# A change to a kernel

A Trainium2 kernel in raw Bass. Each change is traced through the code before it is run; then its result is given, and at the end why.

## The inputs

From the reference program:

~~~python
kernel_name = 'mk_macaron_d1_jaxref_r8_848dd0'
~~~

The reference program's inputs, by name, type and shape:

~~~text
L0_attn_x: float32 [8, 256, 128]
L0_attn_Wq: float32 [128, 128]
L0_attn_bq: float32 [128]
L0_attn_Wk: float32 [128, 32]
L0_attn_bk: float32 [32]
L0_attn_Wv: float32 [128, 32]
L0_attn_bv: float32 [32]
L0_attn_Wo: float32 [128, 128]
L0_attn_bo: float32 [128]
L0_ffn_Wqkv: float32 [6, 128, 3072]
L0_ffn_q_scale: float32 [6, 64]
L0_ffn_k_scale: float32 [6, 64]
L0_ffn_Wo: float32 [6, 1024, 128]
L0_ffn_ln_g: float32 [6, 128]
L0_ffn_ln_b: float32 [6, 128]
L0_ffn_W1: float32 [6, 128, 682]
L0_ffn_b1: float32 [6, 682]
L0_ffn_W2: float32 [6, 341, 128]
L0_ffn_b2: float32 [6, 128]
~~~

## The kernel

This version passes the check below. Parts that the changes do not touch are left out, as marked.

~~~python
from contextlib import ExitStack
import numpy as np
# ... lines 3 to 8 stand in the diff
AX_X = mybir.AxisListType.X
P = 128
DIM = 128
DEPTH = 6
HEADS = 16
DIM_HEAD = 64
HALF = DIM_HEAD // 2
WINDOW = 32
INNER = HEADS * DIM_HEAD
DIM_INNER = int(DIM * 4 * 2 / 3)
QK_SCALE = 8.0
M_HEADS = 16
M_GROUPS = 4
M_DIM = DIM // M_HEADS
M_REP = M_HEADS // M_GROUPS
# ... lines 24 to 30 stand in the diff
BAND = P + WINDOW
KPAD = T + WINDOW
CHUNK = 512
CHUNKS = TOKENS // CHUNK
SEQ_PER_CHUNK = CHUNK // T
FFN_ROWS = [128, 128, DIM_INNER - 256]
FFN_BLOCKS = len(FFN_ROWS)
MASKED = -1.0e30
LN_EPS = 1e-5
INV_NORM_MAX = 1e12
SQ_SCALE = 2.0**16
ACT_SET = "natural_log_exp_and_others"
LN2 = 0.6931471805599453
M_CHUNK_HEADS = 4
M_CHUNKS = M_HEADS // M_CHUNK_HEADS
def rotary_constants():
    f = np.float32
    half = np.arange(0, DIM_HEAD, 2, dtype=f)
    inv_freq = f(1.0) / np.power(f(10000.0), half / f(DIM_HEAD))
    t = np.arange(T, dtype=f)
    angle = (t[:, None] * inv_freq[None, :]).astype(f)
    base = ((half + f(0.4 * DIM_HEAD)) / f(1.4 * DIM_HEAD)).astype(f)
# ... lines 53 to 62 stand in the diff
    k = np.arange(KEYS)[None, None, :]
    seen = (k >= a) & (k <= a + WINDOW) & ((window > 0) | (k >= WINDOW))
    return np.where(seen, 0.0, MASKED).astype(np.float32)
def middle_rotary():
# ... lines 67 to 70 left out
    cos, sin = np.cos(angle)[:, d // 2].T, np.sin(angle)[:, d // 2].T
    return np.ascontiguousarray(np.stack([cos, np.where(d % 2 == 0, -1.0, 1.0)[:, None] * sin], 1).astype(f))
def constants():
# ... lines 74 to 91 stand in the diff
    const_dram = {n: nc.inline_tensor(v, name="const_" + n).ap() for n, v in values.items()}
    with ExitStack() as ctx:
        def sb(name, shape, dt=F32):
            return ctx.enter_context(nc.sbuf_tensor(name, shape, dt))
        def sem(name):
            return ctx.enter_context(nc.semaphore(name))
        ps_pair = [ctx.enter_context(nc.psum_tensor(f"ps_pair{i}", [P, 2, 512], F32)) for i in range(4)]
        bank = [ps_pair[i // 2][:, i % 2, :] for i in range(8)]
# ... lines 100 to 106 stand in the diff
        eps_col = sb("eps_col", [P, 1])
        rnorm_col = sb("rnorm_col", [P, 1])
        xT = sb("xT", [P, TOKENS + T])
        baseT = sb("baseT", [P, TOKENS])
# ... lines 111 to 133 stand in the diff
        prec = sb("prec", [P, 2 * GH])
        band = sb("band", [P, 2 * GH, BAND])
        bandT = sb("bandT", [P, GH, P + WINDOW + P])
        vals = sb("vals", [P, 4, 2, GH * DIM_HEAD])
# ... lines 138 to 145 stand in the diff
        m_bo = sb("m_bo", [P, 1])
# ... lines 147 to 174 stand in the diff
            "m_turned", "m_tsaved", "m_pv", "m_osaved", "m_oturned", "m_otsaved", "m_y", "m_x", "m_prepared",
        )}
        ln_sems = {f: {n: sem(f"{f}_{n}") for n in ("copied", "centred", "squared", "var", "logged", "rstd", "scaled", "normed")}
# ... lines 178 to 217 left out
        def ln_vector(dve, q, base, dst, affine, done=None):
# ... lines 219 to 230 left out
        block = ctx.enter_context(nc.Block())
        @block.sync
        def _(sp):
# ... lines 234 to 236 left out
            sp.dma_start(normed[:, :].rearrange("p (n d) -> p n d", d=DIM), x_in).then_inc(s["x_loaded"], 16)
            def load_layer(layer, done, final):
                wqkv_l = io["wqkv"][bass.ds(layer, 1), :, :].rearrange("l p n -> p (l n)")
                wo_l = io["L0_ffn_Wo"][bass.ds(layer, 1), :, :].rearrange("l (c p) n -> p (l c) n", p=P)
# ... lines 241 to 251 stand in the diff
                if final is not None:
                    sp.wait_ge(s["f_x"], final)
                sp.dma_start(w1[:, :], w1_l).then_inc(s["w_ffn_loaded"], 16)
                sp.dma_start(w2[:, 0:2, :], w2_l[0:2 * P, :].rearrange("(c p) n -> p c n", p=P)).then_inc(s["w_ffn_loaded"], 16)
                sp.dma_start(w2[0:FFN_ROWS[2], 2, :], w2_l[2 * P:DIM_INNER, :]).then_inc(s["w_ffn_loaded"], 16)
# ... lines 257 to 271 left out
            sp.wait_ge(s["out_kept"], 4)
            sp.dma_start(out.rearrange("b (h p) d -> p (b h) d", p=P),
                         normed[:, :].rearrange("p (n d) -> p n d", d=DIM)).then_inc(s["out_stored"], 16)
# ... lines 275 to 321 stand in the diff
                flat = band[:, :, :].rearrange("p i k -> p (i k)")
                for h in range(GH):
# ... lines 324 to 340 stand in the diff
                            to = bank[6][odd * 64:(odd + 1) * 64, pair * T:(pair + 1) * T]
                            v = vals[:, slot, hf, h * DIM_HEAD:(h + 1) * DIM_HEAD]
                            if hf == 0:
                                mm = pe.matmul(to[:, 0:BAND], v, bandT[:, h, 0:BAND], start=True, stop=False, skip_group_check=True)
# ... lines 345 to 352 stand in the diff
            def feed_forward(C0):
                q = ln_sems["ln_ffn"]
# ... lines 355 to 368 left out
                def down(c, first_x):
# ... lines 370 to 374 left out
                    for m, rows in enumerate(FFN_ROWS):
                        mm = pe.matmul(bank[c % 2], w2[0:rows, m, :], f_h[0:rows, c % 2, m, :], start=(m == 0), stop=(m == FFN_BLOCKS - 1))
                    mm.then_inc(s["f_y"], 1)
                return up, down
            def layer_body(stack, layer):
                S0 = stack * DEPTH * STEPS + layer * STEPS
                U0 = stack * DEPTH * (B + 1) + layer * (B + 1)
# ... lines 382 to 394 stand in the diff
                for c in range(CHUNKS + 1):
                    if c < CHUNKS:
# ... lines 397 to 422 stand in the diff
                for i in range(4):
                    t = c * 4 + i
                    mm = pe.transpose(bank[4 + c][:, i * P:(i + 1) * P], normed[:, t * P:(t + 1) * P], ident[:, :])
                mm.then_inc(s["x_turned"], 1)
# ... lines 427 to 506 left out
            for c in range(CHUNKS):
                pe.wait_ge(s["out_summed"], CHUNKS + c + 1)
                for i in range(4):
                    t = c * 4 + i
                    mm = pe.transpose(bank[4 + c][:, i * P:(i + 1) * P], baseT[:, t * P:(t + 1) * P], ident[:, :])
                mm.then_inc(s["out_turned"], 1)
# ... lines 513 to 564 stand in the diff
                for g in range(GROUPS):
                    step(S0, Y0, 0, g, True, False)
# ... lines 567 to 573 stand in the diff
                for c in range(CHUNKS):
                    for m, rows in enumerate(FFN_ROWS):
                        act.wait_ge(s["f_gate"], (C0 + c) * FFN_BLOCKS + m + 1)
                        if c >= 1:
                            act.wait_ge(s["f_mixed"], (C0 + c - 1) * FFN_BLOCKS + m + 1)
                        nc.scalar.activation(f_gelu[0:rows, m, :], bank[2 + m][0:rows, :], ACT.Gelu,
                                             bias=b1[0:rows, 1, m:m + 1]).then_inc(s["f_gelued"], 1)
# ... lines 581 to 619 left out
                layer_body(1, layer)
        @block.vector
# ... lines 622 to 687 stand in the diff
                    at = slice(c * CHUNK, (c + 1) * CHUNK)
                    nc.vector.tensor_copy(shifted[0:64, at], xT[0:64, at])
                    nc.vector.tensor_copy(shifted[64:P, at].rearrange("p (b t) -> p b t", t=T)[:, :, 1:T],
                                          xT[64:P, at].rearrange("p (b t) -> p b t", t=T)[:, :, 0:T - 1]).then_inc(q["copied"], 1)
                dve.wait_ge(s["w_ffn_loaded"], G0 * 64 + 64)
# ... lines 693 to 708 left out
            def add_half(stack):
                dve.wait_ge(s["f_x"], chunks_before(stack, DEPTH))
                for c in range(CHUNKS):
                    at = slice(c * CHUNK, (c + 1) * CHUNK)
                    nc.vector.scalar_tensor_tensor(out=baseT[:, at], in0=xT[:, at], scalar=0.5, in1=baseT[:, at],
                                                   op0=ALU.mult, op1=ALU.add).then_inc(s["out_summed"], 1)
            dve.wait_ge(s["consts_loaded"], 16 * len(values))
            nc.vector.tensor_copy(ident_bf[:, :], ident[:, :])
            nc.vector.tensor_copy(mask_bf[:, :, :].rearrange("p f k -> p (f k)"), cst["mask"][:, :])
            nc.vector.tensor_copy(causal_bf[:, :], cst["causal"][:, :])
            nc.vector.memset(eps_col[:, :], LN_EPS)
# ... lines 720 to 726 stand in the diff
            dve.wait_ge(s["consts_ready"], 1)
            for c in range(CHUNKS):
                dve.wait_ge(s["x_turned"], c + 1)
                nc.vector.tensor_copy(baseT[:, c * CHUNK:(c + 1) * CHUNK], bank[4 + c]).then_inc(s["x_kept"], 1)
# ... lines 731 to 756 left out
            def mid_unit(u):
# ... lines 758 to 798 left out
                at = baseT[:, bass.ds(u * T, T)]
                nc.vector.scalar_tensor_tensor(out=at, in0=bank[1][:, T:2 * T], scalar=m_bo[:, 0:1], in1=at,
                                               op0=ALU.add, op1=ALU.add).then_inc(s["m_x"], 1)
# ... lines 802 to 808 stand in the diff
            add_half(1)
            for c in range(CHUNKS):
                dve.wait_ge(s["out_turned"], c + 1)
# ... lines 812 to 851 stand in the diff
def ln_vector_plain(dve, nc, q, bank, f_rstd, dst, done):
    for c in range(CHUNKS):
        dve.wait_ge(q["rstd"], c + 1)
        nc.vector.tensor_tensor(dst[:, c * CHUNK:(c + 1) * CHUNK], bank[c % 2], f_rstd[:, c % 2, :], ALU.mult).then_inc(q["scaled"], 1)
        dve.wait_ge(q["scaled"], c + 1)
        dve.sem_inc(done, 1)
_AS_THEY_ARE = ["L0_attn_x", "L0_attn_Wq", "L0_attn_bq", "L0_attn_Wk", "L0_attn_bk", "L0_attn_Wv", "L0_attn_bv", "L0_attn_Wo",
                "L0_attn_bo", "L0_ffn_Wo", "L0_ffn_W1", "L0_ffn_W2"]
# ... lines 860 to 869 stand in the diff
        for m, rows in enumerate(FFN_ROWS):
            o = part * DIM_INNER + m * P
# ... lines 872 to 874 left out
def kernel(**inputs):
# ... lines 876 to 878 left out
    arrays, io = {}, {}
    for name, a in laid_out(inputs).items():
        arrays[f"in_{name}"] = a
        io[name] = nc.dram_tensor(f"in_{name}", a.shape, mybir.dt.from_np(a.dtype), kind="ExternalInput").ap()
# ... lines 883 to 886 left out
~~~

## The check

Each version is built for the chip and then run in the instruction-level simulator with its race detector on. The run must end, and the outputs must be finite and agree with the reference within bounds. A version can fail by a data race, a semaphore race, a deadlock, NaN or inf, wrong values, a read of memory that it has not written, or a refusal by the build. The simulator fills memory that was never written with NaN and refuses most reads of bytes that still belong to an earlier tile.

## Change 1, to the kernel above

~~~diff
--- before.py
+++ after.py
@@ -3,6 +3,7 @@
 import concourse.bass as bass
 from concourse import mybir
 F32 = mybir.dt.float32
+F32R = mybir.dt.float32r
 BF16 = mybir.dt.bfloat16
 ALU = mybir.AluOpType
 ACT = mybir.ActivationFunctionType
@@ -24,7 +25,10 @@
 B = 8
 T = 256
 TOKENS = B * T
-GH = P // HALF
+TILES = T // P
+GH = 4
+PAIRS = GH * DIM_HEAD // P
+GCOLS = GH * DIM_HEAD
 GROUPS = HEADS // GH
 STEPS = B * GROUPS
 KEYS = 2 * WINDOW
@@ -53,10 +57,11 @@
     power = ((t - f(T // 2)) / f(WINDOW // 2)).astype(f)
     scale = np.power(base[None, :], power[:, None]).astype(f)
     cos, sin = np.cos(angle), np.sin(angle)
-    cq, sq = cos * scale * f(QK_SCALE), sin * scale * f(QK_SCALE)
-    ck, sk = cos * (f(1.0) / scale), sin * (f(1.0) / scale)
-    rows = np.stack([cq, sq, -sq, ck, sk, -sk]).transpose(2, 0, 1)
-    return np.ascontiguousarray(np.tile(rows, (GH, 1, 1)).astype(f))
+    for_qk = (scale * f(QK_SCALE), f(1.0) / scale)
+    own = np.stack([np.concatenate([cos * s, cos * s], 1) for s in for_qk], 1)
+    partner = np.stack([np.concatenate([-sin * s, sin * s], 1) for s in for_qk], 1)
+    rows = np.stack([own, partner], 1).reshape(TILES, P, 2, 2, DIM_HEAD).transpose(1, 2, 0, 3, 4)
+    return np.ascontiguousarray(rows.astype(f))
 def window_mask():
     a = np.arange(P)[:, None, None] % WINDOW
     window = np.arange(2)[None, :, None] * (P // WINDOW) + np.arange(P)[:, None, None] // WINDOW
@@ -74,18 +79,18 @@
     f = np.float32
     own_head = (np.arange(P)[:, None] // M_DIM == np.arange(M_HEADS)[None, :]).astype(f)
     causal = np.where(np.arange(P)[None, :] <= np.arange(P)[:, None], 0.0, MASKED).astype(f)
-    block = (np.arange(P)[:, None] // HALF == np.arange(P)[None, :] // HALF).astype(f)
     return {
         "identity": np.eye(P, dtype=f),
         "centre": (np.eye(P) - 1.0 / P).astype(f),
         "average": np.full((P, P), 1.0 / P, f),
-        "same_head": block,
         "rotary": rotary_constants().reshape(P, -1),
         "mask": window_mask().reshape(P, -1),
         "m_rotary": middle_rotary().reshape(P, -1),
         "own_head": own_head,
         "causal": causal,
     }
+def stages(g, first, last):
+    return [(not first or g >= k) and (not last or g < k) for k in range(4)]
 def build_macaron(nc, io):
     out = io["out"]
     values = constants()
@@ -100,7 +105,7 @@
         m_out = bank[0].rearrange("p (a n) -> p a n", a=2)[:, :, 0:M_HEADS * (M_DIM + 1)].rearrange("p a (h d) -> p a h d", d=M_DIM + 1)
         cst = {n: sb("c_" + n, list(v.shape)) for n, v in values.items()}
         ident = cst["identity"]
-        rot = cst["rotary"][:, :].rearrange("p (r t) -> p r t", r=6)
+        rot = cst["rotary"][:, :].rearrange("p (r a n) -> p r a n", r=2, a=TILES)
         ident_bf = sb("ident_bf", [P, P], BF16)
         mask_bf = sb("mask_bf", [P, 2, KEYS], BF16)
         causal_bf = sb("causal_bf", [P, P], BF16)
@@ -111,23 +116,27 @@
         shifted = sb("shifted", [P, TOKENS])
         normed = sb("normed", [P, TOKENS])
         wqkv = sb("wqkv", [P, 3 * INNER])
+        w_hi = sb("w_hi", [P, 3 * INNER], F32R)
+        w_lo = sb("w_lo", [P, 3 * INNER], F32R)
         wo = sb("wo", [P, INNER // P, DIM])
         w1 = sb("w1", [P, 2 * DIM_INNER])
         w2 = sb("w2", [P, FFN_BLOCKS, DIM])
         ffn_cols = sb("ffn_cols", [P, 3 + 2 * FFN_BLOCKS])
         b1 = ffn_cols[:, 3:].rearrange("p (a m) -> p a m", a=2)
-        qk_cols = sb("qk_cols", [P, 4])
-        xs = sb("xs", [P, T])
-        tab_a = sb("tab_a", [P, 2, 2, T])
-        tab_b = sb("tab_b", [P, 2, 2, T])
-        squares = sb("squares", [P, 2, 2, T])
-        sqsum = sb("sqsum", [P, 2, T])
-        rot_a = sb("rot_a", [P, 2, 2, T])
-        rot_b = sb("rot_b", [P, 2, 2, T])
-        rotated = sb("rotated", [P, 2, 2, T])
-        rnorm = sb("rnorm", [P, 2, T])
-        qfin = sb("qfin", [P, 2, T])
-        kblock = sb("kblock", [P, 2, GH, KPAD])
+        qk_rows = sb("qk_rows", [P, 2, 2 * DIM_HEAD])
+        xs_hi = sb("xs_hi", [P, T], F32R)
+        xs_lo = sb("xs_lo", [P, T], F32R)
+        tab_a = sb("tab_a", [P, TILES, 2 * DIM_HEAD])
+        tab_b = sb("tab_b", [P, TILES, 2 * DIM_HEAD])
+        squares = sb("squares", [P, TILES * 2 * GCOLS])
+        rot_a = sb("rot_a", [P, TILES * 2 * GCOLS])
+        rot_b = sb("rot_b", [P, TILES * 2 * GCOLS])
+        rotated = sb("rotated", [P, TILES * 2 * GCOLS])
+        qk_norm = sb("qk_norm", [P, TILES * 2 * GCOLS])
+        sqsum = sb("sqsum", [P, TILES * 2 * GH])
+        rnorm = sb("rnorm", [P, TILES * 2 * GH])
+        qfin = sb("qfin", [P, PAIRS, T])
+        kblock = sb("kblock", [P, PAIRS, 2, KPAD])
         nmax = sb("nmax", [P, 2 * GH])
         probs = sb("probs", [P, 2 * GH, KEYS])
         psum_row = sb("psum_row", [P, 2 * GH])
@@ -138,8 +147,9 @@
         outT = sb("outT", [P, INNER // P, T])
         f_sq = sb("f_sq", [P, 2, CHUNK])
         f_rstd = sb("f_rstd", [P, 2, CHUNK])
-        f_gelu = sb("f_gelu", [P, FFN_BLOCKS, CHUNK])
-        f_h = sb("f_h", [P, 2, FFN_BLOCKS, CHUNK])
+        f_mid = sb("f_mid", [P, 3 * FFN_BLOCKS * CHUNK])
+        f_gelu = f_mid[:, 0:FFN_BLOCKS * CHUNK].rearrange("p (m n) -> p m n", m=FFN_BLOCKS)
+        f_h = f_mid[:, FFN_BLOCKS * CHUNK:].rearrange("p (c m n) -> p c m n", c=2, m=FFN_BLOCKS)
         m_w = sb("m_w", [P, 4, P])
         m_wk = sb("m_wk", [P, 2 * M_GROUPS * M_DIM])
         m_wo = sb("m_wo", [P, DIM])
@@ -147,28 +157,27 @@
         m_brow = sb("m_brow", [1, 4, P])
         m_bin = sb("m_bin", [1, P + 2 * M_GROUPS * M_DIM])
         ones_row = sb("ones_row", [1, T])
-        m_h = xs
-        m_rot = rot_a[:, :, :, :].rearrange("p a b t -> p (a b t)")
+        m_h = sb("m_h", [P, T])
+        m_rot = rot_a[:, :]
         m_rope = sb("m_rope", [P, 2, T])
-        m_kz = kblock[:, :, :, :].rearrange("p a b t -> p (a b t)")
-        m_kblock = sb("m_kblock", [P, M_HEADS, T])
+        m_kblock = f_mid[:, 0:M_HEADS * T].rearrange("p (h t) -> p h t", h=M_HEADS)
         m_v = sb("m_v", [P, 2, M_GROUPS, M_DIM + 1])
         m_bcol = sb("m_bcol", [P, 4])
         m_nmax = sb("m_nmax", [P, M_CHUNK_HEADS])
         m_rec = sb("m_rec", [P, 2 * M_HEADS])
-        m_e = [x[:, :, :, :].rearrange("p a b t -> p (a b) t") for x in (rot_b, squares)]
-        m_pT = rotated[:, :, :, :].rearrange("p a b t -> p (a b t)").rearrange("p (k h q) -> p k h q", k=2, h=M_CHUNK_HEADS)
+        m_e = [x[:, :].rearrange("p (h t) -> p h t", h=M_CHUNK_HEADS) for x in (rot_b, squares)]
+        m_pT = rotated[:, :].rearrange("p (k h q) -> p k h q", k=2, h=M_CHUNK_HEADS)
         m_o = sb("m_o", [P, 2, DIM])
         m_oT = sb("m_oT", [P, T])
         s = {n: sem(n) for n in (
             "consts_loaded", "x_loaded", "consts_ready", "m_loaded",
             "w_qkv_loaded", "w_o_loaded", "w_scale_loaded", "w_ffn_loaded",
             "x_turned", "x_kept", "out_summed", "out_turned", "out_kept", "out_stored",
-            "xs_ready", "tables_ready",
-            "qk_ready", "v_ready", "s_ready", "pt_ready", "ss_ready", "pv_ready", "y_ready",
-            "squared", "v_saved", "exped", "pt_saved", "ss_logged", "rnorm_ready", "out_saved",
-            "rotated_parts", "x_updated", "max_ready", "shifted_scores", "sum_ready", "prec_ready", "qk_final",
-            "sqsum_ready", "rotated_ready", "band_ready",
+            "w_rounded", "w_split", "xs_ready", "xs_split", "tables_ready",
+            "qk_ready", "v_ready", "qk_turned", "s_ready", "pt_ready", "pv_ready", "y_ready",
+            "squared", "v_saved", "qk_kept", "exped", "pt_saved", "sqsum_logged", "rnorm_ready", "out_saved",
+            "rotated_parts", "sqsum_ready", "qk_normed", "x_updated", "max_ready", "shifted_scores", "sum_ready", "prec_ready",
+            "rotated_ready", "band_ready",
             "f_gate", "f_a", "f_gelued", "f_mixed", "f_y", "f_x",
             "m_copied", "m_qk", "m_parts", "m_roped", "m_kblocked", "m_vdone", "m_vsaved",
             "m_bturned", "m_bsaved", "m_scores", "m_maxed", "m_shifted", "m_exped", "m_recd",
@@ -241,11 +250,11 @@
                 w1_l = io["L0_ffn_W1"][bass.ds(layer, 1), :, :].rearrange("l p n -> p (l n)")
                 w2_l = io["L0_ffn_W2"][bass.ds(layer, 1), :, :].rearrange("l k n -> (l k) n")
                 if done is not None:
-                    sp.wait_ge(s["v_ready"], done * STEPS)
+                    sp.wait_ge(s["w_split"], done * GROUPS)
                 sp.dma_start(wqkv[:, :], wqkv_l).then_inc(s["w_qkv_loaded"], 16)
                 if done is not None:
                     sp.wait_ge(s["tables_ready"], done)
-                sp.dma_start(qk_cols[:, :], io["qk_cols"][bass.ds(layer, 1), :, :].rearrange("l p n -> p (l n)")).then_inc(s["w_scale_loaded"], 16)
+                sp.dma_start(qk_rows[:, :, :], io["qk_rows"][bass.ds(layer, 1), :, :, :].rearrange("l p a n -> p (l a) n")).then_inc(s["w_scale_loaded"], 16)
                 if done is not None:
                     sp.wait_ge(s["y_ready"], done * B)
                 sp.dma_start(wo[:, :, :], wo_l).then_inc(s["w_o_loaded"], 16)
@@ -275,47 +284,60 @@
             sp.wait_ge(s["out_stored"], 16)
         @block.tensor
         def _(pe):
-            def proj_qk(S0, g, peeled):
-                if not (peeled and g == 0):
-                    pe.wait_ge(s["rotated_parts"], S0 + g)
+            def split_product(to, tile, cols):
+                at = slice(tile * P, (tile + 1) * P)
+                pe.matmul(to, xs_hi[:, at], w_hi[:, cols], start=True, stop=False)
+                pe.matmul(to, xs_hi[:, at], w_lo[:, cols], start=False, stop=False)
+                return pe.matmul(to, xs_lo[:, at], w_hi[:, cols], start=False, stop=True)
+            def proj_qk(N, g, first):
+                if not (first and g == 0):
+                    pe.wait_ge(s["rotated_parts"], N)
+                for tile in range(TILES):
+                    mm = split_product(bank[tile], tile, slice(g * 3 * GCOLS, g * 3 * GCOLS + 2 * GCOLS))
+                mm.then_inc(s["qk_ready"], 1)
+            def proj_v(N, g, first):
+                if not first or g >= 3:
+                    pe.wait_ge(s["out_saved"], N - 2)
+                elif g >= 1:
+                    pe.wait_ge(s["v_saved"], N)
+                for tile in range(TILES):
+                    mm = split_product(bank[6][:, tile * GCOLS:(tile + 1) * GCOLS], tile,
+                                       slice(g * 3 * GCOLS + 2 * GCOLS, (g + 1) * 3 * GCOLS))
+                mm.then_inc(s["v_ready"], 1)
+            def turn_qk(N, g, first, pair):
+                if pair == 0:
+                    pe.wait_ge(s["qk_normed"], N)
+                if not (first and g == 1 and pair == 0):
+                    pe.wait_ge(s["qk_kept"], 2 * (N - 1) + pair)
                 for i in range(2):
-                    for p in range(2):
-                        at = i * INNER + (2 * g + p) * P
-                        mm = pe.matmul(bank[i][:, p * T:(p + 1) * T],
-                                       wqkv[:, at:at + P], xs[:, :],
-                                       start=True, stop=True)
-                mm.then_inc(s["qk_ready"], 1)
-            def proj_v(S0, g, peeled):
-                if not (peeled and g < 3):
-                    pe.wait_ge(s["out_saved"], S0 + g - 2)
-                elif g >= 1:
-                    pe.wait_ge(s["v_saved"], S0 + g)
-                w = wqkv[:, 2 * INNER + g * GH * DIM_HEAD:2 * INNER + (g + 1) * GH * DIM_HEAD]
+                    for tile in range(TILES):
+                        at = ((tile * 2 + i) * PAIRS + pair) * P
+                        mm = pe.transpose(bank[2][:, (i * TILES + tile) * P:(i * TILES + tile + 1) * P], qk_norm[:, at:at + P], ident[:, :])
+                mm.then_inc(s["qk_turned"], 1)
+            def scores(N, g, first, pair):
+                pe.wait_ge(s["qk_kept"], 2 * (N - 1) + pair + 1)
+                if pair == 0:
+                    if not (first and g == 1):
+                        pe.wait_ge(s["shifted_scores"], N - 1)
+                    pe.matmul(bank[3].rearrange("p (f h k) -> p f h k", f=2, h=GH), ident_bf[:, :],
+                              mask_bf[:, :, :].unsqueeze(2).broadcast_to((P, 2, GH, KEYS)), start=True, stop=False,
+                              skip_group_check=True)
                 for hf in range(2):
-                    mm = pe.matmul(bank[6][:, hf * 256:(hf + 1) * 256], xs[:, hf * P:(hf + 1) * P], w, start=True, stop=True)
-                mm.then_inc(s["v_ready"], 1)
-            def scores(S0, g, n):
-                pe.wait_ge(s["qk_final"], S0 + g)
-                if n is None or n >= 2:
-                    pe.wait_ge(s["shifted_scores"], S0 + g - 1)
-                pe.matmul(bank[3].rearrange("p (f h k) -> p f h k", f=2, h=GH), ident_bf[:, :],
-                          mask_bf[:, :, :].unsqueeze(2).broadcast_to((P, 2, GH, KEYS)), start=True, stop=False,
-                          skip_group_check=True)
-                for hf in range(2):
-                    for p in range(2):
-                        for j in range(P // WINDOW):
-                            w = hf * (P // WINDOW) + j
-                            mm = pe.matmul(bank[3][j * WINDOW:(j + 1) * WINDOW, hf * 256:(hf + 1) * 256],
-                                           qfin[:, p, w * WINDOW:(w + 1) * WINDOW],
-                                           kblock[:, p, :, w * WINDOW:w * WINDOW + KEYS],
-                                           start=False, stop=(p == 1), skip_group_check=True)
-                mm.then_inc(s["s_ready"], 1)
-            def turn_probs(S0, U0, g, n, after_y):
-                pe.wait_ge(s["band_ready"], S0 + g - 1)
-                if n is None or n >= 3:
-                    pe.wait_ge(s["pt_saved"], S0 + g - 2)
-                if after_y:
-                    pe.wait_ge(s["x_updated"], U0)
+                    for j in range(P // WINDOW):
+                        w = hf * (P // WINDOW) + j
+                        at = (hf * GH + 2 * pair) * KEYS
+                        mm = pe.matmul(bank[3][j * WINDOW:(j + 1) * WINDOW, at:at + 2 * KEYS],
+                                       qfin[:, pair, w * WINDOW:(w + 1) * WINDOW],
+                                       kblock[:, pair, :, w * WINDOW:w * WINDOW + KEYS],
+                                       start=False, stop=True, skip_group_check=True)
+                if pair == PAIRS - 1:
+                    mm.then_inc(s["s_ready"], 1)
+            def turn_probs(N, Y0, g, first):
+                pe.wait_ge(s["band_ready"], N - 1)
+                if not (first and g == 2):
+                    pe.wait_ge(s["pt_saved"], N - 2)
+                if not first and g == 3:
+                    pe.wait_ge(s["x_updated"], Y0)
                 for h in range(GH):
                     pe.transpose(bank[4][:, h * P:(h + 1) * P], band[:, h, WINDOW:BAND], ident[:, :])
                     pe.transpose(bank[5][:, h * P:(h + 1) * P], band[:, GH + h, WINDOW:BAND], ident[:, :])
@@ -324,17 +346,11 @@
                     at = (GH + h) * BAND + WINDOW - P
                     mm = pe.transpose(bank[7][:, h * WINDOW:(h + 1) * WINDOW], flat[0:WINDOW, at:at + P], ident[0:WINDOW, 0:WINDOW])
                 mm.then_inc(s["pt_ready"], 1)
-            def norms(S0, g, peeled):
-                pe.wait_ge(s["sqsum_ready"], S0 + g + 1)
-                if not (peeled and g == 0):
-                    pe.wait_ge(s["ss_logged"], S0 + g)
-                pe.matmul(bank[2], cst["same_head"][:, :], sqsum[:, :, :].rearrange("p a t -> p (a t)"),
-                          start=True, stop=True).then_inc(s["ss_ready"], 1)
-            def attend(S0, g, n, cur):
-                pe.wait_ge(s["pt_saved"], S0 + g - 1)
-                pe.wait_ge(s["v_saved"], S0 + g + 1 if cur else S0 + g - 1)
-                slot = (g - 2) % 4
-                for pair in range(GH // 2):
+            def attend(N, g, values):
+                pe.wait_ge(s["pt_saved"], N - 2)
+                pe.wait_ge(s["v_saved"], values)
+                slot = (g - 3) % 4
+                for pair in range(PAIRS):
                     for hf in range(2):
                         for odd in range(2):
                             h = 2 * pair + odd
@@ -345,8 +361,9 @@
                             else:
                                 mm = pe.matmul(to[:, P:T], v, bandT[:, h, BAND:BAND + P], start=False, stop=True, skip_group_check=True)
                 mm.then_inc(s["pv_ready"], 1)
-            def project_out(S0, g):
-                pe.wait_ge(s["out_saved"], S0 + g - 2)
+            def project_out(N):
+                pe.wait_ge(s["out_saved"], N - 3)
+                pe.wait_ge(s["pt_saved"], N - 2)
                 for c in range(INNER // P):
                     mm = pe.matmul(bank[7][:, T:2 * T], wo[:, c, :], outT[:, c, :], start=(c == 0), stop=(c == INNER // P - 1))
                 mm.then_inc(s["y_ready"], 1)
@@ -382,13 +399,12 @@
                 Y0 = stack * DEPTH * B + layer * B
                 C0 = stack * DEPTH * CHUNKS + layer * CHUNKS
                 G0 = stack * DEPTH + layer
-                pe.wait_ge(s["w_qkv_loaded"], G0 * 16 + 16)
                 pe.wait_ge(s["f_x"], chunks_before(stack, layer))
                 pe.wait_ge(s["w_o_loaded"], G0 * 16 + 16)
-                attn_unit(S0, U0, Y0, True, False)
+                attn_unit(S0, U0, Y0, G0, True, False)
                 with pe.Fori(1, B) as u:
-                    attn_unit(S0 + u * GROUPS, U0 + u, Y0 + u, False, False)
-                attn_unit(S0 + B * GROUPS, U0 + B, Y0 + B, False, True)
+                    attn_unit(S0 + u * GROUPS, U0 + u, Y0 + u, G0, False, False)
+                attn_unit(S0 + B * GROUPS, U0 + B, Y0 + B, G0, False, True)
                 pe.wait_ge(s["w_ffn_loaded"], G0 * 64 + 64)
                 up, down = feed_forward(C0)
                 X0 = chunks_before(stack, layer)
@@ -397,26 +413,30 @@
                         up(c)
                     if c >= 1:
                         down(c - 1, X0)
-            def attn_unit(S0, U0, Y0, first, last):
+            def attn_unit(S0, U0, Y0, G0, first, last):
                 for g in range(GROUPS):
-                    has1 = (not first or g >= 1) and not (last and g >= 1)
-                    has2 = (not first or g >= 2) and not (last and g >= 2)
-                    n = g if first else None
-                    if not last:
+                    N = S0 + g
+                    stage = stages(g, first, last)
+                    if stage[0]:
                         if g == 0:
-                            pe.wait_ge(s["xs_ready"], U0 + 1)
-                        proj_qk(S0, g, first)
-                        proj_v(S0, g, first)
-                    if not first and g == 2:
-                        project_out(S0, g)
-                    if has1:
-                        scores(S0, g, n)
-                    if has2:
-                        turn_probs(S0, Y0, g, n, not first and g == 2)
-                    if not last:
-                        norms(S0, g, first)
-                    if has2:
-                        attend(S0, g, n, not last)
+                            pe.wait_ge(s["xs_split"], U0 + 1)
+                        if first:
+                            pe.wait_ge(s["w_split"], G0 * GROUPS + g + 1)
+                        proj_qk(N, g, first)
+                    if not first and g == 3:
+                        project_out(N)
+                    if stage[3]:
+                        attend(N, g, S0 if last else N)
+                    if stage[1]:
+                        turn_qk(N, g, first, 0)
+                    if stage[0]:
+                        proj_v(N, g, first)
+                    if stage[1]:
+                        scores(N, g, first, 0)
+                        turn_qk(N, g, first, 1)
+                        scores(N, g, first, 1)
+                    if stage[2]:
+                        turn_probs(N, Y0, g, first)
             pe.wait_ge(s["consts_loaded"], 16 * len(values))
             pe.wait_ge(s["x_loaded"], 16)
             for c in range(CHUNKS):
@@ -513,52 +533,68 @@
         @block.scalar
         def _(act):
             def copy_shifted(u):
-                nc.scalar.copy(xs[0:64, :], xT[0:64, bass.ds(u * T, T)])
-                nc.scalar.copy(xs[64:P, 1:T], xT[64:P, bass.ds(u * T, T - 1)]).then_inc(s["xs_ready"], 1)
+                nc.scalar.copy(xs_hi[0:64, :], xT[0:64, bass.ds(u * T, T)])
+                nc.scalar.copy(xs_hi[64:P, 1:T], xT[64:P, bass.ds(u * T, T - 1)]).then_inc(s["xs_ready"], 1)
+            def keep_qk(N, g, first, pair):
+                act.wait_ge(s["qk_turned"], 2 * (N - 1) + pair + 1)
+                if pair == 0 and not (first and g == 1):
+                    act.wait_ge(s["s_ready"], N - 1)
+                nc.scalar.copy(qfin[:, pair, :], bank[2][:, 0:T])
+                nc.scalar.copy(kblock[0:64, pair, 0, WINDOW:KPAD], bank[2][0:64, T:2 * T])
+                nc.scalar.copy(kblock[64:P, pair, 1, WINDOW:KPAD], bank[2][64:P, T:2 * T]).then_inc(s["qk_kept"], 1)
             def step(S0, Y0, u, g, first, last):
-                has1 = (not first or g >= 1) and not (last and g >= 1)
-                has2 = (not first or g >= 2) and not (last and g >= 2)
-                if not last:
-                    act.wait_ge(s["qk_ready"], S0 + g + 1)
+                N = S0 + g
+                stage = stages(g, first, last)
+                if stage[0]:
+                    act.wait_ge(s["qk_ready"], N + 1)
                     if not (first and g == 0):
-                        act.wait_ge(s["sqsum_ready"], S0 + g)
-                    nc.scalar.activation(squares[:, :, :, :].rearrange("p a b t -> p a (b t)"), ps_pair[0][:, :, :],
+                        act.wait_ge(s["sqsum_ready"], N)
+                    nc.scalar.activation(squares[:, :].rearrange("p (a n) -> p a n", a=TILES), ps_pair[0][:, :, :],
                                          ACT.Square).then_inc(s["squared"], 1)
-                    act.wait_ge(s["v_ready"], S0 + g + 1)
+                if stage[3]:
+                    act.wait_ge(s["pv_ready"], N - 2)
+                    if not first and g == 3:
+                        act.wait_ge(s["y_ready"], Y0)
+                    gp = (g - 3) % GROUPS
+                    nc.scalar.copy(outT[:, 2 * gp:2 * gp + 2, :].rearrange("p a t -> p (a t)"), bank[6]).then_inc(s["out_saved"], 1)
+                if stage[1]:
+                    keep_qk(N, g, first, 0)
+                if stage[0]:
+                    act.wait_ge(s["v_ready"], N + 1)
                     if not first:
-                        act.wait_ge(s["pv_ready"], S0 + g - 3)
+                        act.wait_ge(s["pv_ready"], N - 3)
                     nc.scalar.copy(vals[:, g, :, :].rearrange("p a n -> p (a n)"), bank[6]).then_inc(s["v_saved"], 1)
                     if g == GROUPS - 1:
                         copy_shifted(u + 1)
-                if has1:
-                    act.wait_ge(s["shifted_scores"], S0 + g)
+                if stage[1]:
+                    keep_qk(N, g, first, 1)
+                if stage[0]:
+                    act.wait_ge(s["sqsum_ready"], N + 1)
+                    if not (first and g == 0):
+                        act.wait_ge(s["qk_normed"], N)
+                    nc.scalar.activation(rnorm[:, :], sqsum[:, :], ACT.Ln, scale=SQ_SCALE).then_inc(s["sqsum_logged"], 1)
+                    act.wait_ge(s["sqsum_logged"], N + 1)
+                    nc.scalar.activation(rnorm[:, :], rnorm[:, :], ACT.Exp, scale=-0.5,
+                                         bias=rnorm_col[:, 0:1]).then_inc(s["rnorm_ready"], 1)
+                if stage[1]:
+                    act.wait_ge(s["shifted_scores"], N)
                     nc.scalar.activation(probs[:, :, :], probs[:, :, :], ACT.Exp).then_inc(s["exped"], 1)
-                if has2:
-                    act.wait_ge(s["pt_ready"], S0 + g - 1)
-                    if not first or g >= 3:
-                        act.wait_ge(s["pv_ready"], S0 + g - 2)
+                if stage[2]:
+                    act.wait_ge(s["pt_ready"], N - 1)
+                    if not (first and g == 2):
+                        act.wait_ge(s["pv_ready"], N - 2)
                     nc.scalar.copy(bandT[:, :, 0:P], bank[4].rearrange("p (h q) -> p h q", h=GH))
                     nc.scalar.copy(bandT[:, :, BAND:BAND + P], bank[5].rearrange("p (h q) -> p h q", h=GH))
                     nc.scalar.copy(bandT[:, :, P:BAND], bank[7][:, 0:P].rearrange("p (h q) -> p h q", h=GH)).then_inc(s["pt_saved"], 1)
-                if not last:
-                    act.wait_ge(s["ss_ready"], S0 + g + 1)
-                    if not (first and g == 0):
-                        act.wait_ge(s["qk_final"], S0 + g)
-                    nc.scalar.activation(rnorm[:, :, :].rearrange("p a t -> p (a t)"), bank[2], ACT.Ln, scale=SQ_SCALE).then_inc(s["ss_logged"], 1)
-                    act.wait_ge(s["ss_logged"], S0 + g + 1)
-                    nc.scalar.activation(rnorm[:, :, :], rnorm[:, :, :], ACT.Exp, scale=-0.5,
-                                         bias=rnorm_col[:, 0:1]).then_inc(s["rnorm_ready"], 1)
-                if has2:
-                    act.wait_ge(s["pv_ready"], S0 + g - 1)
-                    if not first and g == 2:
-                        act.wait_ge(s["y_ready"], Y0)
-                    gp = (g - 2) % GROUPS
-                    nc.scalar.copy(outT[:, 2 * gp:2 * gp + 2, :].rearrange("p a t -> p (a t)"), bank[6]).then_inc(s["out_saved"], 1)
             def layer_body(stack, layer):
                 S0 = stack * DEPTH * STEPS + layer * STEPS
                 Y0 = stack * DEPTH * B + layer * B
                 C0 = stack * DEPTH * CHUNKS + layer * CHUNKS
                 G0 = stack * DEPTH + layer
+                act.wait_ge(s["w_qkv_loaded"], G0 * 16 + 16)
+                for g in range(GROUPS):
+                    cols = slice(g * 3 * GCOLS, (g + 1) * 3 * GCOLS)
+                    nc.scalar.copy(w_hi[:, cols], wqkv[:, cols]).then_inc(s["w_rounded"], 1)
                 nc.scalar.preload_act_table_set(ACT_SET)
                 act.wait_ge(s["f_x"], chunks_before(stack, layer))
                 copy_shifted(0)
@@ -567,7 +603,7 @@
                 with act.Fori(1, B) as u:
                     for g in range(GROUPS):
                         step(S0 + u * GROUPS, Y0 + u, u, g, False, False)
-                for g in range(2):
+                for g in range(GROUPS):
                     step(S0 + B * GROUPS, Y0 + B, B, g, False, True)
                 ln_scalar(act, ln_sems["ln_ffn"], C0)
                 act.wait_ge(s["w_ffn_loaded"], G0 * 64 + 64)
@@ -622,66 +658,83 @@
         def _(dve):
             def tables(G0):
                 dve.wait_ge(s["w_scale_loaded"], G0 * 16 + 16)
-                for i in range(2):
-                    for p in range(2):
-                        c = qk_cols[:, 2 * i + p:2 * i + p + 1]
-                        nc.vector.tensor_scalar(tab_a[:, i, p, :], rot[:, 3 * i, :], c, None, ALU.mult)
-                        last = nc.vector.tensor_scalar(tab_b[:, i, p, :], rot[:, 3 * i + 1 + p, :], c, None, ALU.mult)
+                for n, tab in enumerate((tab_a, tab_b)):
+                    last = nc.vector.tensor_tensor(tab[:, :, :], rot[:, n, :, :], qk_rows[:, n:n + 1, :].broadcast_to((P, TILES, 2 * DIM_HEAD)), ALU.mult)
                 last.then_inc(s["tables_ready"], 1)
                 dve.wait_ge(s["tables_ready"], G0 + 1)
-            def step(S0, Y0, u, g, first, last):
-                has1 = (not first or g >= 1) and not (last and g >= 1)
-                if not last:
-                    dve.wait_ge(s["squared"], S0 + g + 1)
+            def split_shifted(U0, u):
+                dve.wait_ge(s["xs_ready"], U0 + 1)
+                nc.vector.tensor_tensor(xs_lo[0:64, :], xT[0:64, bass.ds(u * T, T)], xs_hi[0:64, :].bitcast(F32), ALU.subtract)
+                nc.vector.tensor_tensor(xs_lo[64:P, 1:T], xT[64:P, bass.ds(u * T, T - 1)], xs_hi[64:P, 1:T].bitcast(F32),
+                                        ALU.subtract).then_inc(s["xs_split"], 1)
+            heads = "p (n h d) -> p n h d"
+            def step(S0, U0, Y0, u, g, first, last):
+                N = S0 + g
+                stage = stages(g, first, last)
+                if stage[2]:
+                    dve.wait_ge(s["exped"], N - 1)
+                    nc.vector.tensor_reduce(psum_row[:, :], probs[:, :, :], AX_X, ALU.add).then_inc(s["sum_ready"], 1)
+                    dve.wait_ge(s["sum_ready"], N - 1)
+                    if not (first and g == 2):
+                        dve.wait_ge(s["band_ready"], N - 2)
+                    nc.vector.reciprocal(prec[:, :], psum_row[:, :]).then_inc(s["prec_ready"], 1)
+                if stage[1]:
+                    dve.wait_ge(s["rotated_ready"], N)
+                    dve.wait_ge(s["rnorm_ready"], N)
+                    if not (first and g == 1):
+                        dve.wait_ge(s["qk_turned"], 2 * (N - 1))
+                    by_head = "p (n d) -> p n d"
+                    nc.vector.scalar_tensor_tensor(out=qk_norm[:, :].rearrange(by_head, d=DIM_HEAD),
+                                                   in0=rnorm[:, :].unsqueeze(2).broadcast_to((P, TILES * 2 * GH, DIM_HEAD)), scalar=INV_NORM_MAX,
+                                                   in1=rotated[:, :].rearrange(by_head, d=DIM_HEAD),
+                                                   op0=ALU.min, op1=ALU.mult).then_inc(s["qk_normed"], 1)
+                if stage[0]:
+                    dve.wait_ge(s["squared"], N + 1)
                     if not (first and g == 0):
-                        dve.wait_ge(s["rotated_ready"], S0 + g)
-                    qk = ps_pair[0][:, :, :].rearrange("p a n -> p (a n)")
-                    nc.vector.tensor_tensor(rot_a[:, :, :, :].rearrange("p a b t -> p (a b t)"), qk,
-                                            tab_a[:, :, :, :].rearrange("p a b t -> p (a b t)"), ALU.mult)
-                    nc.vector.tensor_tensor(rot_b[:, :, :, :].rearrange("p a b t -> p (a b t)"), qk,
-                                            tab_b[:, :, :, :].rearrange("p a b t -> p (a b t)"), ALU.mult).then_inc(s["rotated_parts"], 1)
-                if not first and g == 2:
+                        dve.wait_ge(s["rotated_ready"], N)
+                    qk = ps_pair[0][:, :, :].rearrange("p a n -> p (a n)").rearrange(heads, h=GH, d=DIM_HEAD)
+                    a4, b4 = (r[:, :].rearrange(heads, h=GH, d=DIM_HEAD) for r in (rot_a, rot_b))
+                    ta, tb = (r[:, :, :].rearrange("p a (i d) -> p (a i) d", d=DIM_HEAD).unsqueeze(2) for r in (tab_a, tab_b))
+                    nc.vector.tensor_tensor(a4, qk, ta.broadcast_to((P, TILES * 2, GH, DIM_HEAD)), ALU.mult)
+                    for half in range(2):
+                        own, partner = (slice(x * HALF, (x + 1) * HALF) for x in (half, 1 - half))
+                        part = nc.vector.tensor_tensor(b4[:, :, :, own], qk[:, :, :, partner],
+                                                       tb[:, :, :, own].broadcast_to((P, TILES * 2, GH, HALF)), ALU.mult)
+                    part.then_inc(s["rotated_parts"], 1)
+                    if not (first and g == 0):
+                        dve.wait_ge(s["sqsum_logged"], N)
+                    nc.vector.tensor_reduce(sqsum[:, :], squares[:, :].rearrange("p (n d) -> p n d", d=DIM_HEAD), AX_X,
+                                            ALU.add).then_inc(s["sqsum_ready"], 1)
+                if not first and g == 3:
                     dve.wait_ge(s["y_ready"], Y0)
                     at = xT[:, bass.ds((u - 1) * T, T)]
                     nc.vector.tensor_tensor(at, bank[7][:, T:2 * T], at, ALU.add).then_inc(s["x_updated"], 1)
-                if has1:
-                    dve.wait_ge(s["s_ready"], S0 + g)
+                if stage[0] and g == 3:
+                    split_shifted(U0 + 1, u + 1)
+                if stage[1]:
+                    dve.wait_ge(s["s_ready"], N)
                     sc = bank[3].rearrange("p (i k) -> p i k", k=KEYS)
                     nc.vector.tensor_reduce(nmax[:, :], sc, AX_X, ALU.max, negate=True).then_inc(s["max_ready"], 1)
-                    dve.wait_ge(s["max_ready"], S0 + g)
-                    if not first or g >= 2:
-                        dve.wait_ge(s["band_ready"], S0 + g - 1)
+                    dve.wait_ge(s["max_ready"], N)
+                    if not (first and g == 1):
+                        dve.wait_ge(s["band_ready"], N - 1)
                     nc.vector.tensor_tensor(probs[:, :, :], sc, nmax[:, :].unsqueeze(2).broadcast_to((P, 2 * GH, KEYS)),
                                             ALU.add).then_inc(s["shifted_scores"], 1)
-                    dve.wait_ge(s["exped"], S0 + g)
-                    nc.vector.tensor_reduce(psum_row[:, :], probs[:, :, :], AX_X, ALU.add).then_inc(s["sum_ready"], 1)
-                    dve.wait_ge(s["sum_ready"], S0 + g)
-                    nc.vector.reciprocal(prec[:, :], psum_row[:, :]).then_inc(s["prec_ready"], 1)
-                if not last:
-                    dve.wait_ge(s["rotated_ready"], S0 + g + 1)
-                    dve.wait_ge(s["rnorm_ready"], S0 + g + 1)
-                    if not (first and g == 0):
-                        dve.wait_ge(s["s_ready"], S0 + g)
-                    nc.vector.scalar_tensor_tensor(out=qfin[:, :, :], in0=rnorm[:, 0:1, :].broadcast_to((P, 2, T)), scalar=INV_NORM_MAX,
-                                                   in1=rotated[:, 0, :, :], op0=ALU.min, op1=ALU.mult)
-                    for j in range(GH):
-                        r = slice(j * HALF, (j + 1) * HALF)
-                        fin = nc.vector.scalar_tensor_tensor(out=kblock[r, :, j, WINDOW:KPAD], in0=rnorm[r, 1:2, :].broadcast_to((HALF, 2, T)),
-                                                             scalar=INV_NORM_MAX, in1=rotated[r, 1, :, :], op0=ALU.min, op1=ALU.mult)
-                    fin.then_inc(s["qk_final"], 1)
             def layer_body(stack, layer):
                 S0 = stack * DEPTH * STEPS + layer * STEPS
                 Y0 = stack * DEPTH * B + layer * B
                 C0 = stack * DEPTH * CHUNKS + layer * CHUNKS
                 G0 = stack * DEPTH + layer
+                U0 = stack * DEPTH * (B + 1) + layer * (B + 1)
                 tables(G0)
+                split_shifted(U0, 0)
                 for g in range(GROUPS):
-                    step(S0, Y0, 0, g, True, False)
+                    step(S0, U0, Y0, 0, g, True, False)
                 with dve.Fori(1, B) as u:
                     for g in range(GROUPS):
-                        step(S0 + u * GROUPS, Y0 + u, u, g, False, False)
-                for g in range(3):
-                    step(S0 + B * GROUPS, Y0 + B, B, g, False, True)
+                        step(S0 + u * GROUPS, U0 + u, Y0 + u, u, g, False, False)
+                for g in range(GROUPS):
+                    step(S0 + B * GROUPS, U0 + B, Y0 + B, B, g, False, True)
                 dve.wait_ge(s["x_updated"], Y0 + B)
                 q = ln_sems["ln_ffn"]
                 for c in range(CHUNKS):
@@ -720,7 +773,8 @@
             nc.vector.memset(rnorm_col[:, :], 0.5 * LN2 * float(np.log2(SQ_SCALE)))
             nc.vector.memset(kblock[:, :, :, :], 0.0)
             nc.vector.memset(band[:, :, :], 0.0)
-            nc.vector.memset(xs[:, :], 0.0)
+            nc.vector.memset(xs_hi[:, :].bitcast(F32), 0.0)
+            nc.vector.memset(xs_lo[:, :].bitcast(F32), 0.0)
             nc.vector.memset(shifted[:, :], 0.0)
             nc.vector.memset(ones_row[:, :], 1.0)
             nc.vector.memset(xT[:, TOKENS:TOKENS + T], 0.0).then_inc(s["consts_ready"], 1)
@@ -802,7 +856,6 @@
             mid_unit(0)
             with dve.Fori(1, B) as u:
                 mid_unit(u)
-            nc.vector.memset(xs[:, :], 0.0)
             ln_vector_plain(dve, nc, ln_sems["ln_out"], bank, f_rstd, xT, s["f_x"])
             with dve.Fori(0, DEPTH) as layer:
                 layer_body(1, layer)
@@ -812,40 +865,43 @@
                 nc.vector.tensor_copy(normed[:, c * CHUNK:(c + 1) * CHUNK], bank[4 + c]).then_inc(s["out_kept"], 1)
         @block.gpsimd
         def _(pool):
+            def split_weights(G0):
+                for g in range(GROUPS):
+                    cols = slice(g * 3 * GCOLS, (g + 1) * 3 * GCOLS)
+                    pool.wait_ge(s["w_rounded"], G0 * GROUPS + g + 1)
+                    nc.gpsimd.tensor_tensor(w_lo[:, cols], wqkv[:, cols], w_hi[:, cols].bitcast(F32), ALU.subtract).then_inc(s["w_split"], 1)
             def step(S0, g, first, last):
-                has1 = (not first or g >= 1) and not (last and g >= 1)
-                if not last:
-                    pool.wait_ge(s["squared"], S0 + g + 1)
-                    if not first or g >= 2:
-                        pool.wait_ge(s["band_ready"], S0 + g - 1)
-                    if not (first and g == 0):
-                        pool.wait_ge(s["ss_ready"], S0 + g)
-                    nc.gpsimd.tensor_tensor(sqsum[:, :, :], squares[:, :, 0, :], squares[:, :, 1, :], ALU.add).then_inc(s["sqsum_ready"], 1)
-                    pool.wait_ge(s["rotated_parts"], S0 + g + 1)
-                    if not (first and g == 0):
-                        pool.wait_ge(s["qk_final"], S0 + g)
-                    nc.gpsimd.tensor_tensor(rotated[:, :, 0, :], rot_a[:, :, 0, :], rot_b[:, :, 1, :], ALU.add)
-                    nc.gpsimd.tensor_tensor(rotated[:, :, 1, :], rot_a[:, :, 1, :], rot_b[:, :, 0, :], ALU.add).then_inc(s["rotated_ready"], 1)
-                if has1:
-                    if not last:
-                        pool.wait_ge(s["rotated_ready"], S0 + g + 1)
-                    pool.wait_ge(s["prec_ready"], S0 + g)
-                    if not first or g >= 2:
-                        pool.wait_ge(s["pt_ready"], S0 + g - 1)
+                N = S0 + g
+                stage = stages(g, first, last)
+                if stage[2]:
+                    if stage[1]:
+                        pool.wait_ge(s["rotated_ready"], N)
+                    pool.wait_ge(s["prec_ready"], N - 1)
+                    if not (first and g == 2):
+                        pool.wait_ge(s["pt_ready"], N - 2)
                     for j in range(P // WINDOW):
                         r = slice(j * WINDOW, (j + 1) * WINDOW)
                         to = nc.gpsimd.tensor_tensor(band[r, :, j * WINDOW:j * WINDOW + KEYS], probs[r, :, :],
                                                      prec[r, :].unsqueeze(2).broadcast_to((WINDOW, 2 * GH, KEYS)), ALU.mult)
                     to.then_inc(s["band_ready"], 1)
+                if stage[0]:
+                    pool.wait_ge(s["rotated_parts"], N + 1)
+                    if not (first and g == 0):
+                        pool.wait_ge(s["qk_normed"], N)
+                    if stage[2]:
+                        pool.wait_ge(s["band_ready"], N - 1)
+                    nc.gpsimd.tensor_tensor(rotated[:, :], rot_a[:, :], rot_b[:, :], ALU.add).then_inc(s["rotated_ready"], 1)
             def layer_body(stack, layer):
                 S0 = stack * DEPTH * STEPS + layer * STEPS
-                pool.wait_ge(s["consts_ready"], 1)
+                split_weights(stack * DEPTH + layer)
                 for g in range(GROUPS):
                     step(S0, g, True, False)
                 with pool.Fori(1, B) as u:
                     for g in range(GROUPS):
                         step(S0 + u * GROUPS, g, False, False)
-                step(S0 + B * GROUPS, 0, False, True)
+                for g in range(2):
+                    step(S0 + B * GROUPS, g, False, True)
+            pool.wait_ge(s["consts_ready"], 1)
             for stack in range(2):
                 with pool.Fori(0, DEPTH) as layer:
                     layer_body(stack, layer)
@@ -860,10 +916,12 @@
 def laid_out(inputs):
     arrays = {n: np.ascontiguousarray(inputs[n]) for n in _AS_THEY_ARE}
     w = np.asarray(inputs["L0_ffn_Wqkv"])
-    qk = w[:, :, :2 * INNER].reshape(DEPTH, DIM, 2, GROUPS, GH, 2, HALF).transpose(0, 1, 2, 3, 5, 4, 6)
-    arrays["wqkv"] = np.ascontiguousarray(np.concatenate([qk.reshape(DEPTH, DIM, 2 * INNER), w[:, :, 2 * INNER:]], axis=2))
-    scales = [np.asarray(inputs[n]).reshape(DEPTH, 2, HALF).transpose(0, 2, 1) for n in ("L0_ffn_q_scale", "L0_ffn_k_scale")]
-    arrays["qk_cols"] = np.ascontiguousarray(np.tile(np.concatenate(scales, axis=2), (1, GH, 1)))
+    w = w.reshape(DEPTH, DIM, 3, GROUPS, GCOLS).transpose(0, 1, 3, 2, 4)
+    arrays["wqkv"] = np.ascontiguousarray(w.reshape(DEPTH, DIM, 3 * INNER))
+    scales = np.stack([np.asarray(inputs[n]) for n in ("L0_ffn_q_scale", "L0_ffn_k_scale")], axis=1)
+    swapped = scales.reshape(DEPTH, 2, 2, HALF)[:, :, ::-1].reshape(DEPTH, 2, DIM_HEAD)
+    rows = np.stack([scales, swapped], axis=1).reshape(DEPTH, 1, 2, 2 * DIM_HEAD)
+    arrays["qk_rows"] = np.ascontiguousarray(np.tile(rows, (1, P, 1, 1)))
     cols = [np.asarray(inputs[n]) for n in ("L0_ffn_ln_g", "L0_ffn_ln_b", "L0_ffn_b2")]
     b1 = np.asarray(inputs["L0_ffn_b1"])
     for part in range(2):
~~~

### Trace

1. Hunks in order.
 - F32R is added. GH stays 4 (P // HALF was 4), and TILES=2, PAIRS=2, GCOLS=256 are new.
 - The rotary table becomes token-major [128, 2·2·128]. `same_head` goes and `stages` is added.
 - SBUF: w_hi, w_lo, xs_hi, xs_lo and qk_norm are new; kblock becomes [P,2,2,KPAD]; f_gelu, f_h and m_kblock become views of f_mid; m_h gets its own tile.
 - Semaphores: w_rounded, w_split, xs_split, qk_turned, qk_kept, sqsum_logged and qk_normed replace ss_ready, ss_logged and qk_final.
 - SP: wqkv is guarded by w_split, and qk_rows replaces qk_cols.
 - PE: float32r three-term products go to banks 0, 1 and 6, transposes to bank 2, scores to bank 3.
 - ACT, DVE and Pool steps are reordered into four stages; `laid_out` reorders the weights.

2. Space. Added per partition: w_hi and w_lo 2·12288 = 24576 B, xs_hi and xs_lo replace xs (+1024), m_h +1024, qk_norm 4096, qk_rows 1024−16. Removed: m_kblock 16·256·4 = 16384; sqsum and rnorm 2048 each become 64; kblock 2·4·288·4 = 9216 becomes 4608; tab_a and tab_b 4096 each become 2048; the rotary constant 6·256·4 = 6144 becomes 2048; same_head 512. Added is 31728, removed about 33568. The sum shrinks. f_mid holds 9·512 = 4608 words, and m_kblock needs 4096: it fits.

3. The m_kblock alias. Does the middle need zeros or stale values in it? m_kblock previously had its own tile; its writers lie in left-out lines. `own_head` is a constant mask, so each block is presumably written whole by `m_kblocked` instructions. m_kz, a view of kblock, is removed and the printed diff touches no use of it, so it was unused. FFN use of f_mid ends with f_x of stack 0, before the middle. After the middle, the first gelu of stack 1 follows y results and the whole attention. Ordered.

4. kblock zeros. Old middle code could have altered kblock through m_kz, but that name is gone. New kblock is zeroed once; writes touch rows 0:64 at slot 0 and 64:128 at slot 1, columns 32:288. The other half stays zero, giving a block-diagonal over the two heads in a pair. Good.

5. xs zeros. Column 0 of xs_hi rows 64:128 must be zero, as must xs_lo. Memset through bitcast to F32 covers both once, and m_h no longer aliases. The removed later memset was for that alias. Could a float32r operand written by a plain F32 memset be refused as unrounded? Zero is exact under rounding, and the bitcast appears made for the build; no page gives such a refusal.

6. Float32r matmul: moving w_hi[:, cols] has 512 columns for qk, one bank; stationary xs_hi[:, at] is 128 columns. v: 256 columns into bank 6 halves. Three terms: hi·hi, hi·lo, lo·hi. Each accumulation closes before the next starts, so first_mm clearing the bank does no harm; data of half 0 stays.

7. Scores. Mask matmul start=True over 512 columns sets every bit; pair 0 and 1 matmuls accumulate at `(hf*GH+2*pair)*KEYS`, columns width 128. hf=1,pair=1: 384:512. Correct. Between them turn_qk(pair 1) writes bank 2, another bank. Mask index i = hf*4+h matches band's.

8. First trip, first=True, S0=0.
 - g=0: PE waits xs_split≥1 and w_split≥1. ACT rounds four w blocks, copy_shifted(0) gives xs_ready 1. DVE split_shifted waits xs_ready≥1. Pool split_weights waits w_rounded. No cycle.
 - proj_qk gives qk_ready 1, proj_v gives v_ready 1. ACT squares → squared 1; DVE rot parts → rotated_parts 1, sqsum_ready 1; ACT v_saved 1, then Ln, Exp: rnorm_ready 1. Pool rotated_ready 1.
 - g=1, N=1: PE proj_qk waits rotated_parts≥1. Bank 0/1 is also read by Square: DVE waits squared before rotating, so covered. turn_qk(0) waits qk_normed≥1; DVE stage 1 comes first at g=1, waiting rotated_ready 1, rnorm_ready 1. ACT's g=1: Square, keep_qk(0) waiting qk_turned≥1. PE proj_v waits v_saved 1, then scores pair 0 waits qk_kept≥1. turn_qk(1) waits qk_kept≥1, gives qk_turned 2. ACT between: v_ready 2, met because proj_v precedes. keep_qk(1): qk_kept 2. scores(1): s_ready 1.
 - ACT then waits sqsum_ready≥2: DVE stage 0 is ahead of s_ready. Then shifted_scores≥1: DVE after. No cycle.

9. g=2, N=2. DVE stage 2 waits exped≥1, sum, prec_ready 1. Stage 1: qk_turned≥2, rotated_ready≥2. Pool at g=1 stage 0 waits rotated_parts 2 and qk_normed≥1; fine. At g=2 Pool does stage 2 first: prec_ready≥1, band_ready 1, then rotated. PE turn_probs(N=2) waits band_ready≥1. ACT pt_ready≥1, pt_saved 1.

10. g=3: PE attend waits pt_saved≥1 and v_saved≥3. Writer slot (3-3)%4=0. ACT at g=3: Square needs qk_ready 4 (before attend), then pv_ready≥1, out_saved 1. proj_v g=3 waits out_saved≥1 before overwriting bank 6. v_saved copy of g=3 goes to vals slot 3. Next unit g=0, N=4: attend slot 1 waits v_saved≥4, proj_v waits out_saved≥2; vals slot 0 write waits pv_ready≥1. Correct lags.

11. copy_shifted(u+1) after g=3's v copy: ACT waited v_ready N+1, and proj_v is the last PE reader of xs in the unit, proj_qk precedes. xs_lo written by DVE after xs_ready: also after v_ready. DVE g=3 places split_shifted before stage 1's s_ready. Is there a cycle? DVE waits xs_ready; ACT needs v_ready, needing proj_v, which needs attend, then turn_qk(0) (qk_normed already issued by DVE) and out_saved. ACT before that needs pv_ready and, when not first, y_ready Y0; project_out waits out_saved≥N-3 and pt_saved≥N-2.

 With u=1, N=7: out_saved 4 are units g=0..3; done by ACT at N=3..6. y_ready 1. DVE waits y_ready, x_updated. ACT keep_qk(0), v_ready, copy. No cycle. xT reads for u+1 versus x_updated writes of u-1: disjoint, and copy 64:P reads from (u+1)*T. At u=7 the next slice is the T padding, zeroed.

12. Bank 7 sharing: project_out writes columns 256:512, turn_probs columns 0:128. PE's turn_probs waits x_updated≥Y0 at g=3 since DVE reads bank 7, and project_out waits pt_saved≥N-2 since ACT reads bank 7. At N=7, pt_saved 5: the last turn_probs was N=6, giving pt_ready 5. Covered. outT next write: ACT waits y_ready at g=3 before gp=0. Covered.

13. Tail, last=True: stages are g<k: g=0 has 1,2,3; g=1 has 2,3; g=2 has 3; g=3 none but project_out. N=S0+35: out_saved≥S0+32, pt_saved≥S0+33? pt_saved increments once per stage 2, total 32 per layer, so the absolute total after this layer is S0+32. At last g=3, `pe.wait_ge(s["pt_saved"], N - 2)` with N=S0+B*GROUPS+3 gives S0+33.

 Recount with S0 passed as base: attn_unit receives S0+32, N=S0+35, N-2=S0+33. Stage 2 runs for first g=2,3 (2), 7·4 (28), last g=0,1 (2): 32. So the wait asks 33 when 32 can exist in this layer. Earlier check at u=1: N=7, N-2=5; stage 2 runs to g=2 (N=6): 2,3,4,5,6 → 5. In the tail, the N=S0+34 step has no stage 2. Can any other increment come? The next layer's first stage 2 lies behind f_x, which needs this PE stream.

14. Does attend in the tail have the same gap? g=2: N=S0+34, pt_saved≥S0+32, met. out_saved: 1+28+3 = 32, and N-3 = S0+32, met. Only project_out's second wait exceeds. It is unconditional: the call is under `if not first and g == 3`, which the last unit enters.

15. Consequence. PE stops at pt_saved≥33 in layer 0; y_ready stays 7. ACT tail g=3 has no stage, but g=2's out_saved is done; it goes on to ln_scalar. DVE g=3 waits y_ready≥8 for ever. Pool waits in the next layer, or at w_rounded. Nothing else increments pt_saved.

16. Forecast: the values and lags elsewhere hold; the float32r handling is the remaining build question, on which the Trainium skill does not say. The pt_saved wait of 33 against 32 increments is certain on every schedule, so a hang in the tail of layer 0 is expected.

Verdict before the run: it deadlocks (chance of passing: 4 in 100).

### Result

The version deadlocked.

~~~text
DeadlockException: Deadlock detected!
simulate(): machine quiescent with 48 timeline(s) still parked — deadlock:
  core 0 I-2776: parked on SemWait { wait: SyncWait { sync_type: semaphore, id: 198, ant_name: Some("ln_ffn_centred"), wait_mode: sem_ge_reg, wait_value: None, wait_reg: Some("Activation_tmp_2773") }, receive_overhead_ns: 8 }
  core 0 I-3859: parked on SemWait { wait: SyncWait { sync_type: semaphore, id: 125, ant_name: Some("y_ready"), wait_mode: sem_ge_reg, wait_value: None, wait_reg: Some("DVE_tmp_3856") }, receive_overhead_ns: 7 }
  core 0 I-4646: parked on SemWait { wait: SyncWait { sync_type: semaphore, id: 114, ant_name: Some("w_rounded"), wait_mode: sem_ge_reg, wait_value: None, wait_reg: Some("Pool_tmp_4643") }, receive_overhead_ns: 35 }
[cut]
~~~

## Trying a fix

Step 13 found it. `project_out` waits for `pt_saved` 33 in the tail of the first layer, where 32 exist. DVE is therefore parked on `y_ready`, ACT on `ln_ffn_centred` and Pool on `w_rounded`; PE's line is likely in the cut.

~~~diff
--- before.py
+++ after.py
@@ -362,7 +362,7 @@
                                 mm = pe.matmul(to[:, P:T], v, bandT[:, h, BAND:BAND + P], start=False, stop=True, skip_group_check=True)
                 mm.then_inc(s["pv_ready"], 1)
-            def project_out(N):
+            def project_out(N, turned):
                 pe.wait_ge(s["out_saved"], N - 3)
-                pe.wait_ge(s["pt_saved"], N - 2)
+                pe.wait_ge(s["pt_saved"], turned)
                 for c in range(INNER // P):
                     mm = pe.matmul(bank[7][:, T:2 * T], wo[:, c, :], outT[:, c, :], start=(c == 0), stop=(c == INNER // P - 1))
@@ -425,5 +425,5 @@
                         proj_qk(N, g, first)
                     if not first and g == 3:
-                        project_out(N)
+                        project_out(N, N - 3 if last else N - 2)
                     if stage[3]:
                         attend(N, g, S0 if last else N)
~~~

In the tail the last `turn_probs` is at g=1, so `pt_saved` ends at N - 3 as seen from g=3, and that value still covers ACT's last read of bank 7. Other units keep N - 2. The other printed tail counts come out at 32 per layer, and no space is added. What remains is what the hang hid: later layers, the middle stage on the `f_mid` views, and the float32r values against the bounds. Chance of passing: 82 in 100.

The patched version passed the check.

The pass confirms that the tail of each layer ends and the outputs agree; the patched version was not run on a chip. The patch cures the fault. Asking `N - 3` in the tail adds no order, since `attend` one step earlier already waited for the same count, and no overlap is given up. The middle units keep `N - 2`, and no other printed place needs mending. That PE's line is in the cut part is a guess. The sentence above on the other tail counts is too broad: the semaphores that count steps come out at 32 per layer, but `qk_turned` and `qk_kept` rise twice per step and come out at 64, and `y_ready` and `x_updated` rise once per sequence and come out at 8.

## Why change 1 failed

The rule, from the code, is that a wait above every reachable count never passes. The hang guide in the Trainium skill lists unsatisfiable semaphore waits as a cause of hangs, so a chip would hang too (not run).

Before the change `project_out` waited only for `out_saved`. The `attend` of the step before had already waited for the latest `pt_saved`, so bank 7 was free of ACT's read without a wait of its own.

The trace in hindsight. The forecast was right, for the real cause. Step 13 decided it; steps 14 and 15 recount correctly, including `out_saved` at 32.

Step 2 is false in "tab_a and tab_b 4096 each become 2048": the new shape is 2·128 words, 1024 B each. Its "removed about 33568" is also a slip, since its own terms add up to 33664; with 1024 B per table the removed total is 35712, and the sum still shrinks.

Step 10 calls slot 0 the "Writer slot", but `slot = (g - 3) % 4` in `attend` is the slot that PE reads; the lags it checks are right.

Step 3 rests on left-out lines ("presumably"), and step 5 guesses about the build. The deadlock came after a successful build, so the space doubt and the fear of a refusal over float32r close there. The float32r values and the `m_kblock` alias are settled by the patched version, for the simulator only.

To carry over. When a software pipeline gains a stage and a wait is written as step number minus a lag, count in the drain unit how often the producing stage still runs, and compare that total with what each unconditional wait asks.
